# A change to a kernel

A Trainium2 kernel in raw Bass. Each change is traced through the code before it is run; then its result is given, and at the end why.

## The inputs

The reference program's inputs, by name, type and shape:

~~~text
x: float32 [32, 256, 256]
ctx_1024: float32 [32, 120, 256]
L0_attn_input_weights: float32 [256, 256]
L0_attn_xis: float32 [256]
L0_attn_proj_matrix: float32 [256, 256]
L0_xattn_Wq: float32 [256, 256]
L0_xattn_bq: float32 [256]
L0_xattn_Wk: float32 [256, 256]
L0_xattn_bk: float32 [256]
L0_xattn_Wv: float32 [256, 256]
L0_xattn_bv: float32 [256]
L0_xattn_Wo: float32 [256, 256]
L0_xattn_bo: float32 [256]
L0_ffn_cn_w1: float32 [256, 256]
L0_ffn_cn_b1: float32 [256]
L0_ffn_cn_w2: float32 [256, 128]
L0_ffn_cn_b2: float32 [128]
L0_ffn_cn_w3: float32 [128, 64]
L0_ffn_cn_b3: float32 [64]
L0_ffn_cn_w4: float32 [64, 1]
L0_ffn_cn_b4: float32 [1]
L0_ffn_gc_w1: float32 [256, 128]
L0_ffn_gc_b1: float32 [128]
L0_ffn_gc_w2: float32 [128, 64]
L0_ffn_gc_b2: float32 [64]
L0_ffn_gc_w3: float32 [64, 1]
L0_ffn_gc_b3: float32 [1]
L0_ffn_adaptive_range: float32 [1]
L1_attn_W_in: float32 [1024, 256]
L1_attn_conv_w: float32 [512, 1, 4]
L1_attn_conv_b: float32 [512]
L1_attn_A_log: float32 [512, 16]
L1_attn_D: float32 [512]
L1_attn_W_out: float32 [256, 512]
L1_ffn_router_w: float32 [256, 8]
L1_ffn_router_b: float32 [8]
L1_ffn_expert_w: float32 [8, 256, 256]
L1_ffn_expert_b: float32 [8, 256]
~~~

## The kernel

This version passes the check below. Parts that the changes do not touch are left out, as marked.

~~~python
from contextlib import ExitStack
import numpy as np
import concourse.bass as bass
from concourse import mybir
F32 = mybir.dt.float32
BF16 = mybir.dt.bfloat16
ALU = mybir.AluOpType
ACT = mybir.ActivationFunctionType
AX = mybir.AxisListType.X
P = 128
B, S, D = 32, 256, 256
KEYS = 120
HEADS, DK = 16, 16
NB = 2
G = B // NB
T = NB * S
NT = T // P
DC = D // P
# ... lines 19 to 21 left out
INNER, STATES, TAPS = 512, 16, 4
IC = INNER // P
PAD = TAPS - 1
# ... lines 25 to 31 stand in the diff
def scan_plan():
    plan = []
    for c in range(IC):
        for n in range(STATES):
            plan.append(("scan", c, n))
            if c and n == OUT_AFTER:
                plan.append(("out", c - 1, 0))
# ... lines 39 to 44 stand in the diff
                  ("conv_b", IC), ("D", IC), ("A_log", IC * STATES), ("parity", 2)]:
    COLUMNS[_name] = (sum(n for _, n in COLUMNS.values()), _n)
N_COLUMNS = sum(n for _, n in COLUMNS.values())
# ... lines 48 to 60 left out
class Signal:
    def __init__(self, sem, per, head=0):
        self.sem, self.per, self.head = sem, per, head
    def at(self, g, n):
        i, ahead = g if isinstance(g, tuple) else (0, g)
        return i * self.per + (ahead * self.per + n + self.head)
    def start_ahead(self, eng):
        eng.sem_inc(self.sem, self.head)
class Chain(Signal):
    def start(self, eng, g):
        self.eng, self.g, self.n = eng, g, 0
    def then(self, ins):
        self.n += 1
        return ins.then_inc(self.sem, 1)
    def settle(self, behind=0):
        self.eng.wait_ge(self.sem, self.at(self.g, self.n - behind))
# ... lines 77 to 79 left out
    def end(self):
        assert self.n == self.per, (self.n, self.per)
def program(nc, ins, out):
    nc.disable_value_cache = True
    with ExitStack() as ctx:
        def sb(name, shape, dt=F32):
            return ctx.enter_context(nc.sbuf_tensor(name, shape, dt))
        def sem(name, per=1, head=0):
            return Signal(ctx.enter_context(nc.semaphore(name)), per, head)
        def chain(name, per):
            return Chain(ctx.enter_context(nc.semaphore(name)), per)
        bank = [ctx.enter_context(nc.psum_tensor(f"bank{i}", [P, 512], F32)) for i in range(8)]
        W = {name: sb("w_" + name, list(shape)) for name, shape in WEIGHTS.items()}
        def col(name, k=0, rows=P):
            at = COLUMNS[name][0] + k
            return W["columns"][0:rows, at:at + 1]
# ... lines 96 to 101 left out
        wq, wk, wv, wo = (chunks(n, DC) for n in ("wq", "wk", "wv", "wo"))
        cn_w1, cn_w2, gc_w1 = (chunks(n, DC) for n in ("cn_w1", "cn_w2", "gc_w1"))
        winT, woutT = chunks("winT", DC), chunks("woutT", IC)
# ... lines 105 to 121 left out
        ctxT = sb("ctxT", [P, DC, NB * KEYS])
# ... lines 123 to 151 left out
        turn = qT[:, :, :].rearrange("p c (b s) -> p c b s", b=NB)
        xpad = sb("xpad", [P, IC, NB, PAD + S])
        xc = sb("xc", [P, IC, T])
        res = sb("res", [P, IC, T])
        soft = sb("soft", [P, IC, T])
        conv = delta = soft
# ... lines 158 to 200 left out
        n1, n2, n3 = Norm("ln1", x12, x12T), Norm("ln2", x12, x12T), Norm("ln3", x3, x3T, sum3)
        n4, n5, n6 = Norm("ln4", x45, x45T), Norm("ln5", x45, x45T), Norm("ln6", x6, None)
        x1b, acc = x12, x6
        loaded_w = sem("loaded_w")
        loaded_x = sem("loaded_x", 3 * 16)
# ... lines 206 to 216 left out
        feats_ready = sem("feats_ready", DC)
# ... lines 218 to 221 left out
        vals_ready = sem("vals_ready", NB)
        kmask_ready = sem("kmask_ready", DC * 2)
# ... lines 224 to 239 left out
        CYC = 3 * NB
        l1_psum = sem("l1_psum", CYC)
        l1_ready = sem("l1_ready", 2 * CYC)
        l2_psum = sem("l2_psum", CYC)
        l2_ready = sem("l2_ready", CYC)
        l3_psum = sem("l3_psum", CYC)
        l3_ready = sem("l3_ready", CYC)
        l4_psum = sem("l4_psum", CYC)
        gate_ready = sem("gate_ready", CYC)
        cyc_chain = chain("cyc_chain", 3 * CYC)
        z_ready = sem("z_ready", 2 * CYC)
        in_psum = sem("in_psum", 2 * IC)
        in_read = sem("in_read", 2 * IC)
# ... lines 253 to 260 stand in the diff
        decay_ready = sem("decay_ready", STEPS)
        scanned = chain("scanned", len(PLAN))
        ADDS = STATES - 1
# ... lines 264 to 267 left out
        uu_ready = sem("uu_ready", 1)
# ... lines 269 to 277 left out
        MOE = NT * EXPERTS // 2
        expert_ready = sem("expert_ready", MOE)
        acc_start = sem("acc_start", 2)
        expert_added = sem("expert_added", 2 * MOE, 1)
        def norm_add(v, n, g, parts):
            for half, (sub, resid) in enumerate(parts):
                v.wait_ge(n.sub_ready.sem, n.sub_ready.at(g, half + 1))
                v.tensor_tensor(out=n.sum[:, 2 * half:2 * half + 2, :], in0=sub, in1=resid,
                                op=ALU.add).then_inc(n.sum_ready.sem, 1)
# ... lines 287 to 297 left out
        def norm_rstd(a, n, g):
            a.wait_ge(n.var_ready.sem, n.var_ready.at(g, 1))
            a.activation(n.logv[:, :], n.mv[:, :, 1], ACT.Ln, bias=eps[:, :]).then_inc(n.log_ready.sem, 1)
            a.wait_ge(n.log_ready.sem, n.log_ready.at(g, 1))
            a.activation(n.rstd[:, :], n.logv[:, :], ACT.Exp, scale=-0.5).then_inc(n.rstd_ready.sem, 1)
        def norm_apply(v, n, g):
            v.wait_ge(n.rstd_ready.sem, n.rstd_ready.at(g, 1))
            for t in range(NT):
                v.tensor_scalar(n.x[:, t, :], n.sum[:, t, :], n.mv[:, t, 0:1], n.rstd[:, t:t + 1],
                                ALU.subtract, ALU.mult).then_inc(n.x_ready.sem, 1)
        def norm_turn(pe, n, g, banks):
            for c in range(DC):
                for t in range(NT):
                    pe.wait_ge(n.x_ready.sem, n.x_ready.at(g, t + 1))
                    last = pe.transpose(banks[c][:, t * P:(t + 1) * P], n.x[:, t, c * P:(c + 1) * P], ident[:, :])
                last.then_inc(n.turned.sem, 1)
        def norm_copy(a, n, g, banks):
            for c in range(DC):
                a.wait_ge(n.turned.sem, n.turned.at(g, c + 1))
                a.copy(n.xT[:, c, :], banks[c][:, :]).then_inc(n.xT_ready.sem, 1)
        def tiles(bank_, half=None):
            return bank_[:, :].rearrange("p (t d) -> p t d", t=2)
        SCORES = [bank[0], bank[1], bank[2], bank[5]]
        OUT12 = [bank[2], bank[0]]
# ... lines 322 to 327 stand in the diff
        @block.sync
        def _(sp):
# ... lines 330 to 332 left out
            def at(tensor, g):
                return tensor[g[0] + g[1]] if isinstance(g, tuple) else tensor[g]
            def load_front(g):
                sp.dma_start(x0T[:, :, :], at(ins["xT"], g)).then_inc(loaded_x.sem, 16)
                sp.dma_start(x0[:, :, :], at(ins["x"], g)).then_inc(loaded_x.sem, 16)
                sp.dma_start(ctxT[:, :, :], at(ins["ctxT"], g)).then_inc(loaded_x.sem, 16)
            def load_back(g):
                sp.dma_start(ctxTb[:, :, :], at(ins["ctxT"], g)).then_inc(loaded_ctx.sem, 16)
# ... lines 341 to 376 left out
        def _(pe):
            def mm(o, l, r, start, stop):
                return pe.matmul(o, l, r, start=start, stop=stop)
# ... lines 380 to 398 left out
            def project(g, n, ready, lhsT, rhs, k, banks):
                pe.wait_ge(ready.sem, ready.at(g, ready.per))
                for t in range(NT):
                    for c in range(k):
                        last = mm(banks[t // 2][:, t % 2 * D:t % 2 * D + D], lhsT[:, c, t * P:(t + 1) * P],
# ... lines 404 to 428 stand in the diff
            def scores(g, s0, s1):
                pe.wait_ge(vals_ready.sem, vals_ready.at(g, NB))
                pe.wait_ge(qT_ready.sem, qT_ready.at(g, DC))
                pe.wait_ge(kmask_ready.sem, kmask_ready.at(g, DC * 2))
                for u in range(2 * s0, 2 * s1, 2):
# ... lines 434 to 436 left out
                    for e in range(DC):
                        for r in (r0, r0 + 1):
                            last = mm(SCORES[r][:, e * 240:(e + 1) * 240],
                                      qT[r * 32:(r + 1) * 32, e, t * P:(t + 1) * P],
# ... lines 441 to 449 stand in the diff
                                        smax_hi[:, t, :, :, :].rearrange("p r a h -> p (r a h)"), ident16[:, :])
                last.then_inc(smaxT_psum.sem, 1)
            def weigh(g, s):
                b, pair = divmod(s, HEADS // 2)
# ... lines 454 to 505 left out
            def layer(g, n, s):
# ... lines 507 to 526 left out
                else:
                    pe.wait_ge(l3_ready.sem, l3_ready.at(g, s + 1))
                    mm(bank[b][:, 0:S], W["cn_w4"][:, :], h3[:, b, :], True, True).then_inc(l4_psum.sem, 1)
            def rotate_back(g, b):
                for t in (2 * b, 2 * b + 1):
                    pe.wait_ge(z_ready.sem, z_ready.at(g, 2 * (CYC - NB) + 2 * (t // 2) + 2))
                    for c in range(DC):
                        last = pe.transpose(OUT3[t // 2][:, t % 2 * D + c * P:t % 2 * D + (c + 1) * P],
# ... lines 535 to 556 stand in the diff
                              woutT[:, c, :], c == 0, c == IC - 1)
                    if t % 2 and c == IC - 1:
                        last.then_inc(n4.sub_ready.sem, 1)
            def gated_in(g):
                pe.wait_ge(n4.xT_ready.sem, n4.xT_ready.at(g, DC))
                pe.wait_ge(loaded_ctx.sem, loaded_ctx.at(g, 32))
                for b in range(NB):
                    for c in range(DC):
# ... lines 565 to 573 stand in the diff
                              ctxb[:, t // 2, :], True, True)
                    if t % 2:
                        last.then_inc(n5.sub_ready.sem, 1)
            def router(g):
                pe.wait_ge(n5.xT_ready.sem, n5.xT_ready.at(g, DC))
# ... lines 579 to 595 left out
            def experts(g, s0, s1):
                for s in range(s0, s1):
                    pair, t = s // NT, s % NT
                    if s >= 2:
                        pe.wait_ge(expert_added.sem, expert_added.at(g, added_after(s - 2)))
                    else:
                        pe.wait_ge(acc_start.sem, acc_start.at(g, 2))
                    for c in range(DC):
# ... lines 604 to 610 stand in the diff
                    rotate_back(m, 1)
# ... lines 612 to 660 stand in the diff
                    if f is not None:
                        attend(f, k, k + 1)
# ... lines 663 to 686 stand in the diff
                        if s >= NB:
                            layer(f, 1, s)
                        if s == 0:
# ... lines 690 to 702 stand in the diff
                    layer(f, 4, CYC - 1)
                    rotate_back(f, 0)
# ... lines 705 to 716 stand in the diff
                const_v.start(v, 0)
                for k in range(RING):
                    const_v.then(v.memset(a_ring[:, k, :, 0:1], 0.0))
                const_v.then(v.memset(xpad[:, :, :, 0:PAD], 0.0))
# ... lines 721 to 748 left out
                v.tensor_scalar(decay[:, :], decay[:, :], -1.0, None, ALU.mult).then_inc(const_v2.sem, 1)
                v.wait_ge(const_v2.sem, 7)
            def ln1_sum(g):
                v.wait_ge(loaded_x.sem, loaded_x.at(g, 48))
                norm_add(v, n1, g, [(tiles(OUT12[h]), x0[:, 2 * h:2 * h + 2, :]) for h in range(2)])
                norm_stats(v, n1, g)
            def values(g):
# ... lines 756 to 762 stand in the diff
                for u in range(2 * s0, 2 * s1):
                    t, r = divmod(u, 4)
                    v.wait_ge(scores_ready.sem, scores_ready.at(g, u + 1))
                    v.tensor_reduce(smax[:, t, :].rearrange("p (e r h) -> p r e h", e=DC, r=4)[:, r, :, :],
                                    SCORES[r][:, 0:480].rearrange("p (e h k) -> p e h k", e=DC, h=2),
                                    AX, ALU.max).then_inc(smax_ready.sem, 1)
# ... lines 769 to 796 left out
            def rotate(g, s):
# ... lines 798 to 807 left out
                v.tensor_tensor(out=z0, in0=z0, in1=turn[:, 0, b, :], op=ALU.add).then_inc(z_ready.sem, 1)
                v.tensor_tensor(out=z1, in0=z1, in1=turn[:, 1, b, :], op=ALU.subtract).then_inc(z_ready.sem, 1)
                if s == CYC - 1:
                    cyc_chain.end()
# ... lines 812 to 840 stand in the diff
                    if n == 0:
                        v.wait_ge(xc2_ready.sem, xc2_ready.at(g, c + 1))
                    if k >= HRING:
                        pc, pn = divmod(k - HRING, STATES)
# ... lines 845 to 855 left out
            def states(g, upto):
                if g is None:
                    return
                if scanned.n is None:
                    scanned.start(v, g)
                while scanned.n < upto:
                    step(g, *PLAN[scanned.n])
                if upto == len(PLAN):
# ... lines 864 to 870 stand in the diff
                v.tensor_tensor(out=uu[:, :], in0=MB[0][0:KEYS, :], in1=ug[:, :], op=ALU.mult)\
                    .then_inc(uu_ready.sem, 1)
            def ln5_sum(g):
                norm_add(v, n5, g, [(tiles(MB[h]), n4.x[:, 2 * h:2 * h + 2, :]) for h in range(2)])
# ... lines 875 to 914 left out
            def combine(g, s0, s1):
# ... lines 916 to 931 left out
            def ln6_stats(g):
# ... lines 933 to 942 left out
                n.chain.end()
            def ln6_apply(g):
                n = n6
                v.wait_ge(n.rstd_ready.sem, n.rstd_ready.at(g, 1))
# ... lines 947 to 967 stand in the diff
                    maxima(f, 2, 3)
                if b is not None:
                    route(b)
                states(m, 2)
# ... lines 972 to 981 left out
                if f is not None:
                    maxima(f, 5, 8)
                    negate_maxima(f)
                states(m, 8)
                if f is not None:
# ... lines 987 to 1052 stand in the diff
                a.preload_act_table_set("natural_log_exp_and_others")
            def setup():
                nat()
                a.wait_ge(loaded_w.sem, 16 * (len(W) + 1))
                at, n = COLUMNS["A_log"]
                a.activation(decay[:, :], W["columns"][:, at:at + n], ACT.Exp).then_inc(const_a.sem, 1)
# ... lines 1059 to 1064 left out
            def feat(g, r):
                a.wait_ge(dots_ready.sem, dots_ready.at(g, r + 1))
                a.activation(feats[:, r, :], bank[r][:, :], ACT.Exp, bias=rf_bias[:, r:r + 1])\
                    .then_inc(feats_ready.sem, 1)
            def keys(g):
                a.wait_ge(kT_psum.sem, kT_psum.at(g, 1))
# ... lines 1071 to 1077 stand in the diff
                for c in range(DC):
                    a.wait_ge(n2.turned.sem, n2.turned.at(g, c + 1))
                    for b in range(NB):
                        a.activation(n2.xT[:, c, b * S:(b + 1) * S], TURN[c][:, b * S:(b + 1) * S], ACT.Copy,
                                     accum_out=zsum[:, c, b:b + 1]).then_inc(n2.xT_ready.sem, 1)
            def queries(g):
                for e in range(DC):
                    a.wait_ge(q_psum.sem, q_psum.at(g, e + 1))
                    a.activation(qT[:, e, :], bank[2 - e][:, :], ACT.Identity, bias=col("bq", e))\
                        .then_inc(qT_ready.sem, 1)
# ... lines 1088 to 1111 left out
            def network(g, n, s):
                b = s % NB
                if n == 1:
                    a.wait_ge(l1_psum.sem, l1_psum.at(g, s + 1))
                    for r in range(2):
                        a.activation(h1[:, b, r, :], bank[b][:, r * S:(r + 1) * S], ACT.Gelu,
                                     bias=col("cn_b1", r)).then_inc(l1_ready.sem, 1)
# ... lines 1119 to 1126 left out
                else:
# ... lines 1128 to 1130 left out
                    a.activation(gate[:, b, :], bank[b][:, 0:S], ACT.Tanh, bias=half_b4[:, :], scale=0.5)\
# ... lines 1132 to 1155 stand in the diff
                    return
                for k in range(decays_done[0], upto):
                    c, n = divmod(k, STATES)
                    if n == 0:
                        a.wait_ge(delta_ready.sem, delta_ready.at(g, c + 1))
                    if n == (SQUARE_AT if c else 0):
                        if c:
                            a.wait_ge(scanned.sem, scanned.at(g, AFTER["scan", c - 1, STATES - 1]))
                        a.activation(xc2, xc[:, c, :], ACT.Square).then_inc(xc2_ready.sem, 1)
                    if k >= RING:
                        a.wait_ge(scanned.sem, scanned.at(g, AFTER["scan", (k - RING) // STATES,
                                                                   (k - RING) % STATES]))
# ... lines 1168 to 1171 left out
            def gated(g):
                a.preload_act_table_set("gelu_apprx_tanh_and_others")
                a.wait_ge(u_psum.sem, u_psum.at(g, 1))
                a.activation(ug[:, :], MB[0][0:KEYS, :], ACT.Gelu_apprx_tanh).then_inc(ug_ready.sem, 1)
            def route(g):
                a.wait_ge(logit_ready.sem, logit_ready.at(g, 1))
                a.activation(prob[:, :, :], logit[:, :, :], ACT.Exp).then_inc(prob_ready.sem, 1)
            def copy_weights(g):
                a.wait_ge(weight_turned.sem, weight_turned.at(g, 1))
# ... lines 1181 to 1224 stand in the diff
                        if k == 4:
                            invert_sums(f, 0)
# ... lines 1227 to 1236 stand in the diff
                if f is not None:
# ... lines 1238 to 1242 left out
                    for s in range(CYC):
# ... lines 1244 to 1246 left out
                            global_network(f, 3)
# ... lines 1248 to 1267 stand in the diff
                p.wait_ge(loaded_w.sem, 16 * (len(W) + 1))
                for c in range(DC):
                    p.tensor_tensor(out=rf_sq[:, c, :], in0=rfwT[:, c, :], in1=rfwT[:, c, :], op=ALU.mult)\
# ... lines 1271 to 1276 left out
            def norms(g):
                p.wait_ge(loaded_x.sem, loaded_x.at(g, 48))
                p.wait_ge(dots_ready.sem, dots_ready.at(g, 0))
                if g != 0:
                    p.wait_ge(ctxnT_ready.sem, ctxnT_ready.at(g, 0))
                sq_chain.start(p, g)
                for c in range(DC):
                    sq_chain.then(p.tensor_tensor(out=sq[:, c, :], in0=x0T[:, c, :], in1=x0T[:, c, :], op=ALU.mult))
                sq_chain.settle()
                sq_chain.end()
                p.tensor_tensor(out=sqsum[:, :], in0=sq[:, 0, :], in1=sq[:, 1, :], op=ALU.add)\
                    .then_inc(sqsum_ready.sem, 1)
            def add_bias(g):
                p.wait_ge(n1.turned.sem, n1.turned.at(g, DC))
# ... lines 1291 to 1302 stand in the diff
                        p.wait_ge(scanned.sem, scanned.at(g, AFTER["scan", c, n]))
                        if n > 1:
                            p.wait_ge(summed.sem, summed.at(g, c * ADDS + n - 1))
                        first = h_ring[:, (k - 1) % HRING, :] if n == 1 else total
                        p.tensor_tensor(out=total, in0=first, in1=h_ring[:, k % HRING, :], op=ALU.add)\
# ... lines 1308 to 1326 stand in the diff
    def rows_to_chunks(a):
# ... lines 1328 to 1386 left out
~~~

## The check

Each version is built for the chip and then run in the instruction-level simulator with its race detector on. The run must end, and the outputs must be finite and agree with the reference within bounds. A version can fail by a data race, a semaphore race, a deadlock, NaN or inf, wrong values, a read of memory that it has not written, or a refusal by the build. The simulator fills memory that was never written with NaN and refuses most reads of bytes that still belong to an earlier tile. The race detector takes semaphore waits and drains, with what follows from them, as order. Queue order serves between TensorE's matmuls and transposes, except in the row-tile case below; on another engine it does not order a compute instruction's write after an earlier compute instruction's read, whatever the distance. It also counts as data races, when nothing orders them, two engines on one PSUM bank and 32-partition quadrant, reads included; two matmuls from different row tiles of one tiling mode into one bank and quadrant; and two Pool instructions in which different Q7 cores both read or both write the same 16 partitions, the cores being counted from each operand's start partition. A wait on an engine's compute instruction covers its earlier compute instructions. Most reads of SBUF or PSUM bytes last written under another tensor's name are refused, padding included.

## Change 1, to the kernel above

~~~diff
--- before.py
+++ after.py
@@ -25,7 +25,7 @@
 EXPERTS = 8
 RFS = 256
 EPS = 1e-5
-RING = 8
+RING = 12
 HRING = 6
 OUT_AFTER = 4
 SQUARE_AT = 4
@@ -39,6 +39,7 @@
     return plan + [("out", IC - 1, 0)]
 PLAN = scan_plan()
 AFTER = {step: k + 1 for k, step in enumerate(PLAN)}
+BEFORE_COUPLING = AFTER["scan", (IC * STATES - RING - 1) // STATES, (IC * STATES - RING - 1) % STATES]
 COLUMNS = {}
 for _name, _n in [("xis", DC), ("bq", DC), ("bk", DC), ("cn_b1", 2), ("cn_b2", 1), ("cn_b3", 1), ("cn_b4", 1),
                   ("gc_b1", 1), ("gc_b2", 1), ("gc_b3", 1), ("range", 1), ("sign", 1), ("conv_w", IC * TAPS),
@@ -253,8 +254,9 @@
         conv_chain = chain("conv_chain", IC * (TAPS - 1))
         conv_ready = sem("conv_ready", IC)
         xc_ready = sem("xc_ready", IC)
-        exp_ready = sem("exp_ready", 1)
-        soft_ready = sem("soft_ready", 1)
+        exp_ready = sem("exp_ready", IC)
+        soft_ready = sem("soft_ready", IC)
+        kept_ready = sem("kept_ready", 1)
         xc2_ready = sem("xc2_ready", IC)
         delta_ready = sem("delta_ready", IC)
         STEPS = IC * STATES
@@ -322,6 +324,7 @@
         OUT3 = [bank[2], bank[4]]
         TURN = [bank[4], bank[5]]
         MB = [bank[6], bank[7]]
+        IN = [bank[4 + j % 2 if j < IC else 4][:, :] for j in range(2 * IC)]
         def added_after(s):
             return 4 * (s // 2) + 3 + s % 2
         block = ctx.enter_context(nc.Block())
@@ -404,25 +407,27 @@
                                   rhs[:, c, :], c == 0, c == k - 1)
                     if t % 2:
                         last.then_inc(n.sub_ready.sem, 1)
-            def key_values(g):
-                pe.wait_ge(feats_ready.sem, feats_ready.at(g, DC))
+            def keys(g, f):
+                pe.wait_ge(loaded_x.sem, loaded_x.at(g, 48))
+                if f is not None:
+                    pe.wait_ge(n2.xT_ready.sem, n2.xT_ready.at(f, DC * NB))
                 for e in range(DC):
                     for c in range(DC):
-                        last = mm(bank[1][:, e * 240:(e + 1) * 240], wk[:, c, e * P:(e + 1) * P], ctxT[:, c, :],
+                        last = mm(bank[4][:, e * 240:(e + 1) * 240], wk[:, c, e * P:(e + 1) * P], ctxT[:, c, :],
                                   c == 0, c == DC - 1)
                 last.then_inc(kT_psum.sem, 1)
-                pe.wait_ge(n1.sum_ready.sem, n1.sum_ready.at(g, 2))
+            def values(g, f):
+                if f is not None:
+                    pe.wait_ge(n2.sum_ready.sem, n2.sum_ready.at(f, 2))
                 for b in range(NB):
                     for c in range(DC):
-                        last = mm(bank[0][0:KEYS, b * D:(b + 1) * D], ctxT[:, c, b * KEYS:(b + 1) * KEYS],
+                        last = mm(bank[2][0:KEYS, b * D:(b + 1) * D], ctxT[:, c, b * KEYS:(b + 1) * KEYS],
                                   wv[:, c, :], c == 0, c == DC - 1)
                 last.then_inc(v_psum.sem, 1)
             def queries(g):
                 pe.wait_ge(n1.xT_ready.sem, n1.xT_ready.at(g, DC))
                 pe.wait_ge(n1.sum_ready.sem, n1.sum_ready.at(g, 2))
                 for e in range(DC):
-                    if e == 1:
-                        pe.wait_ge(kmask_ready.sem, kmask_ready.at(g, DC * 2))
                     for c in range(DC):
                         last = mm(bank[2 - e][:, :], wq[:, c, e * P:(e + 1) * P], n1.xT[:, c, :], c == 0, c == DC - 1)
                     last.then_inc(q_psum.sem, 1)
@@ -441,9 +446,11 @@
                                       kmask[r * 32:(r + 1) * 32, t // 2, e, :, :], True, True)
                             if e:
                                 last.then_inc(scores_ready.sem, 1)
-            def turn_maxima(g):
+            def turn_maxima(g, m):
                 pe.wait_ge(hi_ready.sem, hi_ready.at(g, 1))
                 pe.wait_ge(n1.xT_ready.sem, n1.xT_ready.at(g, DC))
+                if m is not None:
+                    pe.wait_ge(in_read.sem, in_read.at(m, 2 * IC))
                 smaxT_bank = bank[4][:, 0:T // 2].bitcast(BF16)
                 for t in range(NT):
                     last = pe.transpose(smaxT_bank[:, t * P:(t + 1) * P],
@@ -535,22 +542,22 @@
                                             n2.xT[:, c, t * P:(t + 1) * P], ident[:, :])
                     if t % 2:
                         last.then_inc(n3.sub_ready.sem, 1)
-            def mamba_in(g, b, j0, j1):
+            def mamba_in(g, f, j0, j1):
                 if j0 == 0:
                     pe.wait_ge(n3.xT_ready.sem, n3.xT_ready.at(g, DC))
+                if j0 == IC and f is not None:
+                    pe.wait_ge(n1.xT_ready.sem, n1.xT_ready.at(f, DC))
                 for j in range(j0, j1):
-                    if j == 1 and b is not None:
-                        pe.wait_ge(uu_ready.sem, uu_ready.at(b, 1))
                     if j >= 2:
-                        pe.wait_ge(in_read.sem, in_read.at(g, j - 1))
+                        pe.wait_ge(in_read.sem, in_read.at(g, j if j >= IC else j - 1))
                     for c in range(DC):
-                        last = mm(MB[(j + 1) % 2][:, :], winT[:, c, j * P:(j + 1) * P], n3.xT[:, c, :], c == 0, c == DC - 1)
+                        last = mm(IN[j], winT[:, c, j * P:(j + 1) * P], n3.xT[:, c, :], c == 0, c == DC - 1)
                     last.then_inc(in_psum.sem, 1)
-            def mamba_out(g, b, k0, k1):
+            def mamba_out(g, k0, k1):
                 for k in range(k0, k1):
                     t, c = divmod(k, IC)
-                    if k == 0 and b is not None:
-                        pe.wait_ge(expert_added.sem, expert_added.at(b, 2 * MOE))
+                    if k == 0:
+                        pe.wait_ge(expert_added.sem, expert_added.at(g, 0))
                     if t == 0:
                         pe.wait_ge(scanned.sem, scanned.at(g, AFTER["out", c, 0]))
                     last = mm(MB[t // 2][:, t % 2 * D:t % 2 * D + D], yT[:, c, t // 2, t % 2 * P:t % 2 * P + P],
@@ -565,9 +572,7 @@
                         last = mm(MB[0][0:KEYS, b * S:(b + 1) * S], ctxTb[:, c, b * KEYS:(b + 1) * KEYS],
                                   n4.xT[:, c, b * S:(b + 1) * S], c == 0, c == DC - 1)
                 last.then_inc(u_psum.sem, 1)
-            def gated_out(g, m):
-                if m is not None:
-                    pe.wait_ge(in_read.sem, in_read.at(m, 2 * IC))
+            def gated_out(g):
                 pe.wait_ge(uu_ready.sem, uu_ready.at(g, 1))
                 for t in range(NT):
                     last = mm(MB[t // 2][:, t % 2 * D:t % 2 * D + D], uu[:, t * P:(t + 1) * P],
@@ -604,7 +609,7 @@
                         last = mm(MB[s % 2][:, :], n5.xT[:, c, t * P:(t + 1) * P],
                                   expert_w[:, c, pair * 2 * D:(pair + 1) * 2 * D], c == 0, c == DC - 1)
                     last.then_inc(expert_ready.sem, 1)
-            def turn(f, m, b):
+            def turn(f, m, b, nxt):
                 if f is not None:
                     rfs(f, 0)
                 if m is not None:
@@ -612,49 +617,56 @@
                 if f is not None:
                     rfs(f, 1)
                 if b is not None:
-                    norm_turn(pe, n4, b, MB)
+                    mamba_out(b, 0, 8)
+                if m is not None:
+                    norm_turn(pe, n3, m, TURN)
+                if b is not None:
+                    mamba_out(b, 8, 16)
+                if m is not None:
+                    mamba_in(m, f, 0, IC)
                 if f is not None:
                     if m is not None:
                         pe.wait_ge(n3.sum_ready.sem, n3.sum_ready.at(m, 2))
+                    else:
+                        pe.wait_ge(vals_ready.sem, vals_ready.at(f, NB))
+                        pe.wait_ge(kmask_ready.sem, kmask_ready.at(f, DC * 2))
                     project(f, n1, feats_ready, feats, rf_out, DC, OUT12)
                 if b is not None:
+                    norm_turn(pe, n4, b, MB)
                     gated_in(b)
-                if m is not None:
-                    norm_turn(pe, n3, m, TURN)
-                if f is not None:
-                    key_values(f)
-                if m is not None:
-                    mamba_in(m, b, 0, IC)
-                if f is not None:
+                if f is not None:
+                    if m is not None:
+                        pe.wait_ge(in_read.sem, in_read.at(m, IC))
                     norm_turn(pe, n1, f, TURN)
-                if m is not None:
-                    mamba_in(m, b, IC, 2 * IC)
-                if f is not None:
                     queries(f)
-                if b is not None:
-                    gated_out(b, m)
-                if f is not None:
                     scores(f, 0, 2)
                 if b is not None:
+                    gated_out(b)
+                if f is not None:
+                    scores(f, 2, 3)
+                if b is not None:
                     norm_turn(pe, n5, b, MB)
                 if f is not None:
-                    scores(f, 2, 3)
+                    scores(f, 3, 4)
                 if b is not None:
                     router(b)
                 if f is not None:
-                    scores(f, 3, 4)
+                    scores(f, 4, 5)
                 if b is not None:
                     turn_weights(b)
-                if f is not None:
-                    scores(f, 4, 5)
+                if m is not None:
+                    mamba_in(m, f, IC, IC + 1)
                 if b is not None:
                     expert_bias(b)
-                if f is not None:
-                    scores(f, 5, 8)
+                for j in range(3):
+                    if f is not None:
+                        scores(f, 5 + j, 6 + j)
+                    if m is not None:
+                        mamba_in(m, f, IC + 1 + j, IC + 2 + j)
                 if b is not None:
                     experts(b, 0, 1)
                 if f is not None:
-                    turn_maxima(f)
+                    turn_maxima(f, m)
                 if b is not None:
                     experts(b, 1, 2)
                 for k in range(NB * HEADS // 2 + 2):
@@ -663,24 +675,19 @@
                     if b is not None and k % 2 and k < 17:
                         experts(b, 2 + k // 2, 3 + k // 2)
                 if b is not None:
-                    experts(b, 10, 11)
-                if b is not None:
-                    experts(b, 11, 12)
+                    experts(b, 10, 12)
                 if f is not None:
                     project(f, n2, ctxnT_ready, ctxnT, wo, DC, OUT12)
                 if b is not None:
-                    experts(b, 12, 14)
+                    experts(b, 12, 13)
                 if f is not None:
                     norm_turn(pe, n2, f, TURN)
                 if b is not None:
-                    experts(b, 14, 15)
+                    experts(b, 13, 14)
                 if f is not None:
                     layer(f, 1, 0)
                     glob(f, 1)
                     layer(f, 1, 1)
-                if b is not None:
-                    experts(b, 15, 16)
-                if f is not None:
                     glob(f, 2)
                 for s in range(CYC):
                     if f is not None:
@@ -690,13 +697,14 @@
                             glob(f, 3)
                         else:
                             layer(f, 4, s - 1)
-                    out = 4 * (s - 1) if m is not None and 1 <= s < 5 else None
-                    if out is not None:
-                        mamba_out(m, b, out, out + 2)
+                    if s == 1 and nxt is not None:
+                        keys(nxt, f)
+                    if s == 2 and nxt is not None:
+                        values(nxt, f)
                     if f is not None:
                         layer(f, 2, s)
-                    if out is not None:
-                        mamba_out(m, b, out + 2, out + 4)
+                    if b is not None and s in (1, 2):
+                        experts(b, 13 + s, 14 + s)
                     if f is not None:
                         layer(f, 3, s)
                 if f is not None:
@@ -705,12 +713,15 @@
             setup()
             dots_ready.start_ahead(pe)
             pe.wait_ge(const_a.sem, 1 + DC)
-            turn(0, None, None)
-            turn(1, 0, None)
-            with pe.Fori(0, G - 2) as i:
-                turn((i, 2), (i, 1), (i, 0))
-            turn(None, G - 1, G - 2)
-            turn(None, None, G - 1)
+            keys(0, None)
+            values(0, None)
+            turn(0, None, None, 1)
+            turn(1, 0, None, 2)
+            with pe.Fori(0, G - 3) as i:
+                turn((i, 2), (i, 1), (i, 0), (i, 3))
+            turn(G - 1, G - 2, G - 3, None)
+            turn(None, G - 1, G - 2, None)
+            turn(None, None, G - 1, None)
         @block.vector
         def _(v):
             def setup():
@@ -756,7 +767,7 @@
                 v.wait_ge(v_psum.sem, v_psum.at(g, 1))
                 for b in range(NB):
                     v.tensor_tensor(out=vals[:, b, :, 0:DK],
-                                    in0=bank[0][0:KEYS, b * D:(b + 1) * D].rearrange("p (h d) -> p h d", h=HEADS),
+                                    in0=bank[2][0:KEYS, b * D:(b + 1) * D].rearrange("p (h d) -> p h d", h=HEADS),
                                     in1=row("bv")[0:KEYS, :].rearrange("p (h d) -> p h d", h=HEADS),
                                     op=ALU.add).then_inc(vals_ready.sem, 1)
             def maxima(g, s0, s1):
@@ -812,29 +823,30 @@
             def ln3_sum(g):
                 norm_add(v, n3, g, [(tiles(OUT3[h]), n2.x[:, 2 * h:2 * h + 2, :]) for h in range(2)])
                 norm_stats(v, n3, g)
-            def convolve(g):
-                conv_chain.start(v, g)
-                for c0 in range(0, IC, 2):
-                    v.wait_ge(in_read.sem, in_read.at(g, c0 + 2))
-                    for k in range(TAPS):
-                        for c in range(c0, c0 + 2):
-                            o = conv[:, c, :].rearrange("p (b s) -> p b s", b=NB)
-                            x = xpad[:, c, :, k:k + S]
-                            w = col("conv_w", c * TAPS + k)
-                            if k:
-                                conv_chain.settle(1)
-                            if k == 0:
-                                step = v.tensor_scalar(o, x, w, None, ALU.mult)
-                            else:
-                                step = v.scalar_tensor_tensor(out=o, in0=x, scalar=w, in1=o, op0=ALU.mult,
-                                                              op1=ALU.add)
-                            if k < TAPS - 1:
-                                conv_chain.then(step)
-                            else:
-                                step.then_inc(conv_ready.sem, 1)
-                                if c == c0:
-                                    conv_chain.settle()
-                conv_chain.end()
+            def convolve(g, c0):
+                if c0 == 0:
+                    conv_chain.start(v, g)
+                v.wait_ge(in_read.sem, in_read.at(g, c0 + 2))
+                for k in range(TAPS):
+                    for c in range(c0, c0 + 2):
+                        o = conv[:, c, :].rearrange("p (b s) -> p b s", b=NB)
+                        x = xpad[:, c, :, k:k + S]
+                        w = col("conv_w", c * TAPS + k)
+                        if k:
+                            conv_chain.settle(1)
+                        if k == 0:
+                            step = v.tensor_scalar(o, x, w, None, ALU.mult)
+                        else:
+                            step = v.scalar_tensor_tensor(out=o, in0=x, scalar=w, in1=o, op0=ALU.mult,
+                                                          op1=ALU.add)
+                        if k < TAPS - 1:
+                            conv_chain.then(step)
+                        else:
+                            step.then_inc(conv_ready.sem, 1)
+                            if c == c0:
+                                conv_chain.settle()
+                if c0 + 2 == IC:
+                    conv_chain.end()
             def step(g, what, c, n):
                 k = c * STATES + n
                 if what == "scan":
@@ -864,7 +876,8 @@
                     scanned.end()
                     scanned.n = None
             def ln4_sum(g):
-                norm_add(v, n4, g, [(tiles(MB[h]), n3.x[:, 2 * h:2 * h + 2, :]) for h in range(2)])
+                v.wait_ge(kept_ready.sem, kept_ready.at(g, 1))
+                norm_add(v, n4, g, [(tiles(MB[h]), n4.x[:, 2 * h:2 * h + 2, :]) for h in range(2)])
                 norm_stats(v, n4, g)
             def gated(g):
                 v.wait_ge(ug_ready.sem, ug_ready.at(g, 1))
@@ -947,21 +960,23 @@
                 for t in range(NT):
                     v.tensor_scalar(n.x[:, t, :], acc[:, t, :], n.mv[:, t, 0:1], n.rstd[:, t:t + 1],
                                     ALU.subtract, ALU.mult).then_inc(n.x_ready.sem, 1)
-            def turn_(f, m, b):
+            def turn_(f, m, b, nxt):
+                if b is not None:
+                    ln4_sum(b)
+                    norm_apply(v, n4, b)
+                if m is not None:
+                    convolve(m, 0)
                 if f is not None:
                     ln1_sum(f)
                     norm_apply(v, n1, f)
+                if m is not None:
+                    convolve(m, 2)
                 if b is not None:
                     gated(b)
                 if f is not None:
-                    values(f)
-                if m is not None:
-                    convolve(m)
+                    maxima(f, 0, 2)
                 if b is not None:
                     ln5_sum(b)
-                if f is not None:
-                    maxima(f, 0, 2)
-                if b is not None:
                     norm_apply(v, n5, b)
                 states(m, 1)
                 if f is not None:
@@ -987,66 +1002,65 @@
                     copy_maxima(f)
                 if b is not None:
                     combine(b, 0, 2)
-                states(m, 17)
+                states(m, 14)
                 if b is not None:
                     combine(b, 2, 4)
-                states(m, 26)
+                states(m, 21)
                 if f is not None:
                     normalize_context(f, 0)
                 if b is not None:
                     combine(b, 4, 6)
-                states(m, 34)
+                states(m, 28)
                 if b is not None:
                     combine(b, 6, 8)
-                states(m, 42)
+                states(m, 35)
                 if b is not None:
                     combine(b, 8, 10)
-                states(m, 44)
+                states(m, 38)
                 if f is not None:
                     normalize_context(f, 1)
-                states(m, 48)
+                states(m, 43)
                 if b is not None:
                     combine(b, 10, 12)
-                states(m, 52)
+                states(m, 46)
                 if f is not None:
                     ln2_sum(f)
-                states(m, 53)
+                states(m, 47)
                 if f is not None:
                     norm_apply(v, n2, f)
                 if b is not None:
                     combine(b, 12, 14)
-                states(m, 58)
-                if b is not None:
-                    combine(b, 14, 16)
-                states(m, len(PLAN) - 1)
+                states(m, BEFORE_COUPLING)
                 if f is not None:
                     global_base(f)
                 for s in range(CYC):
+                    states(m, BEFORE_COUPLING + 3 + 2 * s)
                     if f is not None:
                         rotate(f, s)
-                    if s == 0:
-                        states(m, len(PLAN))
-                    if b is not None and s == 3:
+                    if nxt is not None and s == 1:
+                        values(nxt)
+                    if b is not None and s == 2:
+                        combine(b, 14, 16)
+                    if b is not None and s == 4:
                         ln6_stats(b)
-                    if m is not None and s == CYC - 2:
-                        ln4_sum(m)
-                if m is not None:
-                    norm_apply(v, n4, m)
+                states(m, len(PLAN))
                 if f is not None:
                     ln3_sum(f)
+                if b is not None:
+                    ln6_apply(b)
                 if f is not None:
                     norm_apply(v, n3, f)
-                if b is not None:
-                    ln6_apply(b)
             scanned.n = None
             setup()
             expert_added.start_ahead(v)
-            turn_(0, None, None)
-            turn_(1, 0, None)
-            with v.Fori(0, G - 2) as i:
-                turn_((i, 2), (i, 1), (i, 0))
-            turn_(None, G - 1, G - 2)
-            turn_(None, None, G - 1)
+            values(0)
+            turn_(0, None, None, 1)
+            turn_(1, 0, None, 2)
+            with v.Fori(0, G - 3) as i:
+                turn_((i, 2), (i, 1), (i, 0), (i, 3))
+            turn_(G - 1, G - 2, G - 3, None)
+            turn_(None, G - 1, G - 2, None)
+            turn_(None, None, G - 1, None)
         @block.scalar
         def _(a):
             def nat():
@@ -1071,7 +1085,7 @@
                 for e in range(DC):
                     for k in range(2):
                         a.activation(kmask[:, :, e, k, :],
-                                     bank[1][:, e * 240:(e + 1) * 240].rearrange("p (b j) -> p b j", b=NB),
+                                     bank[4][:, e * 240:(e + 1) * 240].rearrange("p (b j) -> p b j", b=NB),
                                      ACT.Identity, bias=kbias[:, e, k:k + 1], scale=col("parity", k))\
                             .then_inc(kmask_ready.sem, 1)
             def copy_and_sum(g):
@@ -1132,24 +1146,30 @@
                         .then_inc(gate_ready.sem, 1)
             def mamba_in(g, j0, j1):
                 for j in range(j0, j1):
-                    if j == IC:
-                        a.preload_act_table_set("silu_and_others")
                     a.wait_ge(in_psum.sem, in_psum.at(g, j + 1))
-                    src = MB[(j + 1) % 2][:, :]
                     if j < IC:
-                        a.copy(xpad[:, j, :, PAD:PAD + S], src.rearrange("p (b s) -> p b s", b=NB))\
+                        a.copy(xpad[:, j, :, PAD:PAD + S], IN[j].rearrange("p (b s) -> p b s", b=NB))\
                             .then_inc(in_read.sem, 1)
                     else:
-                        a.activation(res[:, j - IC, :], src, ACT.Silu).then_inc(in_read.sem, 1)
-            def silu_conv(g):
-                for c in range(IC):
+                        a.activation(res[:, j - IC, :], IN[j], ACT.Silu).then_inc(in_read.sem, 1)
+            def silu():
+                a.preload_act_table_set("silu_and_others")
+            def silu_conv(g, c0, c1):
+                for c in range(c0, c1):
                     a.wait_ge(conv_ready.sem, conv_ready.at(g, c + 1))
                     a.activation(xc[:, c, :], conv[:, c, :], ACT.Silu, bias=col("conv_b", c)).then_inc(xc_ready.sem, 1)
-            def softplus(g):
-                a.wait_ge(xc_ready.sem, xc_ready.at(g, IC))
-                a.activation(soft[:, :, :], xc[:, :, :], ACT.Exp, scale=-1.0).then_inc(exp_ready.sem, 1)
-                a.wait_ge(exp_ready.sem, exp_ready.at(g, 1))
-                a.activation(soft[:, :, :], soft[:, :, :], ACT.Ln, bias=1.0).then_inc(soft_ready.sem, 1)
+            def softplus(g, c0, c1):
+                for c in range(c0, c1):
+                    a.wait_ge(xc_ready.sem, xc_ready.at(g, c + 1))
+                    a.activation(soft[:, c, :], xc[:, c, :], ACT.Exp, scale=-1.0).then_inc(exp_ready.sem, 1)
+                for c in range(c0, c1):
+                    a.wait_ge(exp_ready.sem, exp_ready.at(g, c + 1))
+                    a.activation(soft[:, c, :], soft[:, c, :], ACT.Ln, bias=1.0).then_inc(soft_ready.sem, 1)
+            def keep(g, b):
+                if b is not None:
+                    a.wait_ge(acc_start.sem, acc_start.at(b, 2))
+                a.wait_ge(n3.x_ready.sem, n3.x_ready.at(g, NT))
+                a.copy(n4.x[:, :, :], n3.x[:, :, :]).then_inc(kept_ready.sem, 1)
             decays_done = [0]
             def decays(g, upto):
                 if g is None:
@@ -1181,44 +1201,54 @@
                 a.copy(weightT[:, :], MB[1][0:EXPERTS, :]).then_inc(weightT_ready.sem, 1)
             def gelu():
                 a.preload_act_table_set("gelu_and_others")
-            def turn_(f, m, b):
+            def turn_(f, m, b, nxt):
                 if f is not None:
                     feat(f, 0)
                     feat(f, 1)
                 if m is not None:
                     norm_rstd(a, n3, m)
+                    norm_copy(a, n3, m, TURN)
+                    mamba_in(m, 0, 2)
+                if b is not None:
+                    norm_rstd(a, n4, b)
+                if m is not None:
+                    mamba_in(m, 2, IC)
                 if b is not None:
                     norm_copy(a, n4, b, MB)
                 if f is not None:
                     norm_rstd(a, n1, f)
+                if m is not None:
+                    silu()
+                    silu_conv(m, 0, 2)
+                if f is not None:
+                    norm_copy(a, n1, f, TURN)
+                if m is not None:
+                    silu_conv(m, 2, IC)
+                if f is not None:
+                    queries(f)
                 if b is not None:
                     gated(b)
-                if m is not None:
-                    norm_copy(a, n3, m, TURN)
-                if f is not None:
-                    keys(f)
-                if m is not None:
-                    mamba_in(m, 0, IC)
-                if f is not None:
-                    norm_copy(a, n1, f, TURN)
-                if m is not None:
-                    mamba_in(m, IC, 2 * IC)
-                    silu_conv(m)
                 nat()
-                if f is not None:
-                    queries(f)
-                if m is not None:
-                    softplus(m)
+                if m is not None:
+                    softplus(m, 0, 2)
+                decays(m, 4)
                 if b is not None:
                     norm_rstd(a, n5, b)
                     norm_copy(a, n5, b, MB)
+                if m is not None:
+                    softplus(m, 2, IC)
                 decays(m, 6)
                 if b is not None:
                     route(b)
                 decays(m, 8)
                 if b is not None:
                     copy_weights(b)
-                for k, ahead in enumerate((11, 15, 21, 25, 29, 31, 38, 42)):
+                decays(m, 12)
+                if m is not None:
+                    silu()
+                    mamba_in(m, IC, 2 * IC)
+                    nat()
+                for k, ahead in enumerate((12, 16, 20, 24, 28, 31, 36, 40)):
                     decays(m, ahead)
                     if f is not None:
                         softmax(f, 2 * k, 2 * k + 2)
@@ -1227,10 +1257,12 @@
                 if f is not None:
                     invert_sums(f, 1)
                 decays(m, 46)
+                if m is not None:
+                    keep(m, b)
+                decays(m, 50)
+                if f is not None:
+                    norm_rstd(a, n2, f)
                 decays(m, 54)
-                if f is not None:
-                    norm_rstd(a, n2, f)
-                decays(m, 56)
                 if f is not None:
                     copy_and_sum(f)
                 decays(m, STEPS)
@@ -1248,20 +1280,22 @@
                         else:
                             network(f, 4, s - 1)
                         network(f, 2, s)
+                        if nxt is not None and s == 1:
+                            keys(nxt)
                         network(f, 3, s)
                     network(f, 4, CYC - 1)
                     nat()
-                if m is not None:
-                    norm_rstd(a, n4, m)
                 if b is not None:
                     norm_rstd(a, n6, b)
             setup()
-            turn_(0, None, None)
-            turn_(1, 0, None)
-            with a.Fori(0, G - 2) as i:
-                turn_((i, 2), (i, 1), (i, 0))
-            turn_(None, G - 1, G - 2)
-            turn_(None, None, G - 1)
+            keys(0)
+            turn_(0, None, None, 1)
+            turn_(1, 0, None, 2)
+            with a.Fori(0, G - 3) as i:
+                turn_((i, 2), (i, 1), (i, 0), (i, 3))
+            turn_(G - 1, G - 2, G - 3, None)
+            turn_(None, G - 1, G - 2, None)
+            turn_(None, None, G - 1, None)
         @block.gpsimd
         def _(p):
             def setup():
@@ -1291,12 +1325,14 @@
                 p.tensor_tensor(out=x1b[:, :, :], in0=n1.x[:, :, :], in1=row("bo").unsqueeze(1).to_broadcast([P, NT, D]),
                                 op=ALU.add).then_inc(x1b_ready.sem, 1)
             def deltas(g):
-                p.wait_ge(soft_ready.sem, soft_ready.at(g, 1))
                 for c in range(IC):
+                    p.wait_ge(soft_ready.sem, soft_ready.at(g, c + 1))
                     p.tensor_tensor(out=delta[:, c, :], in0=xc[:, c, :], in1=soft[:, c, :], op=ALU.add)\
                         .then_inc(delta_ready.sem, 1)
-            def add_states(g):
+            def add_states(g, nxt):
                 for c in range(IC):
+                    if c == IC - 1 and nxt is not None:
+                        norms(nxt)
                     total = ysum[:, c % 2, :]
                     for n in range(1, STATES):
                         k = c * STATES + n
@@ -1308,19 +1344,22 @@
                             .then_inc(summed.sem, 1)
                     p.wait_ge(summed.sem, summed.at(g, (c + 1) * ADDS))
                     p.tensor_tensor(out=total, in0=total, in1=res[:, c, :], op=ALU.mult).then_inc(scaled.sem, 1)
-            def turn_(f, m):
-                if f is not None:
-                    norms(f)
+            def turn_(f, m, nxt):
+                if f is not None:
                     add_bias(f)
                 if m is not None:
                     deltas(m)
-                    add_states(m)
+                    add_states(m, nxt)
+                elif nxt is not None:
+                    norms(nxt)
             setup()
-            turn_(0, None)
-            turn_(1, 0)
-            with p.Fori(0, G - 2) as i:
-                turn_((i, 2), (i, 1))
-            turn_(None, G - 1)
+            norms(0)
+            turn_(0, None, 1)
+            turn_(1, 0, 2)
+            with p.Fori(0, G - 3) as i:
+                turn_((i, 2), (i, 1), (i, 3))
+            turn_(G - 1, G - 2, None)
+            turn_(None, G - 1, None)
 def host_arrays(x, ctx_1024, **w):
     x, c = np.asarray(x), np.asarray(ctx_1024)
     w = {k: np.asarray(a) for k, a in w.items()}
~~~

### Trace

1. Hunks in order.
- `RING` 8→12: `a_ring` slots. `BEFORE_COUPLING` is new.
- `exp_ready`, `soft_ready` count IC per group; `kept_ready` is new; `IN` puts mamba inputs on banks 4/5, then bank 4 alone.
- PE: `keys` to bank 4, `values` to bank 2, one group ahead; `turn_maxima` waits `in_read`; `mamba_out` moves one turn later; the turn is reordered.
- Vector: `values` reads bank 2, `convolve` is split, `ln4_sum` opens the next turn and reads `n4.x`; new state budgets.
- Scalar: split softplus, `keep`, late second half of `mamba_in`, `keys(nxt)`.
- Pool: per-chunk deltas, `norms(nxt)` inside `add_states`.
- Every printed loop becomes Fori(0, G-3) plus a peeled turn; sync is unchanged.

2. Loop counts. G=16. Turns are f=0, f=1, i=0..12 giving f=2..14, then f=15, then two drains. `(i, 3)` reaches 15. Pool has the same sequence less the last drain. Each group gets each piece once.

3. Does `BEFORE_COUPLING` fit the ring? 64-12-1=51 is c=3, n=3. Two outs precede it, so its index is 53 and AFTER is 54. `decays(m, STEPS)` has its last k=63 wait for k=51, AFTER 54, which `states(m, BEFORE_COUPLING)` reaches. The plan has 68 steps; `+3+2*s` at s=5 is 67, so `scanned` is closed only by the final call. Consistent.

4. Can `SQUARE_AT` deadlock the new budgets? The square for c=1 is made at decay k=20 and needs AFTER 16; vector has only done 14 before `combine(b, 2, 4)`. That combine needs experts 2 and 3, issued after attend 1 and 3, whose softmax comes in scalar trips 0 and 1 (decays 12, 16). Trip 3 (24) then meets `states(m, 21)`. For c=2, decay 36 is in trip 7 and needs AFTER 33; vector is inside `states(m, 35)` with k≤31 available. Expert 8 needs additions already made by `combine(b, 6, 8)`. For c=3, `decays(m, 54)` needs AFTER 50; vector at 47 passes `norm_apply(v, n2, f)`, whose rstd precedes decays 54, then `combine(b, 12, 14)`, whose expert 13 follows `norm_turn` n2. No cycle.

5. Start of a turn. PE issues `mamba_out(b, 0, 8)`, n3 turn, `mamba_out(b, 8, 16)`, `mamba_in` 0..3. Scalar copies n3, reads inputs 0 and 1, then does n4 rstd; vector does `ln4_sum(b)`, n4 apply, `convolve(m, 0)`. Vector's n3 apply at the previous turn's tail waits for `norm_rstd(a, n3, m)`, which needs the dots of rfs; PE issues those earlier. Each wait points backwards.

6. Is `yT` overwritten too soon? The out steps' writes for m are on vector after `ln4_sum(b)`, which waits both `n4.sub_ready` increments and so all mamba_out matmuls. MB before mamba_out: `expert_added.at(b, 0)` is b·2·MOE+1, the value after the previous group's last addition with head 1; for b=0 it is 1 from `start_ahead`. Closed for these writes.

7. `keep` copies `n3.x` to `n4.x`, which share `x45` with n5. It waits `acc_start.at(b, 2)`; PE's n5 transposes are covered by scalar's earlier n5 copy. `n3.x` is rewritten by vector only after the next `norm_rstd` n3, later on scalar than `keep`. `kept_ready` guards `ln4_sum`. Ordered.

8. Does Pool read `res` before Silu writes it? The product waits only on `summed`. That follows scan n=15, whose decay 15 is issued on scalar after `mamba_in(m, IC, 2 * IC)`, since only 12 decays precede it. A wait on that decay covers the earlier Silu writes. Closed through `scanned`.

9. Banks 4 and 5. `mamba_in` j=1 follows `n3.xT_ready`; n1 turn follows `in_read.at(m, IC)`; j=4 waits `n1.xT_ready` and in_read 4, j=5 waits 5. `scores` uses 0, 1, 2, 5, disjoint from bank 4. `turn_maxima` waits for 2·IC reads. `keys(nxt)` waits `n2.xT_ready`. `rotate_back(f, 0)` writes only bank 2, after z_ready on vector behind `values(nxt)`; `rotate_back(m, 1)` writes bank 4 behind gates made after scalar's `keys`. `project` n1 on bank 2 is guarded by `n3.sum_ready`, or by `vals_ready` when m is None. The Trainium skill says two engines on one bank and quadrant collide, reads included; the printed waits separate these. The bank of `glob` is not printed.

10. Pool `norms(nxt)` waits `ctxnT_ready` of f. Vector gives `normalize_context(f, 1)` after state 38, while Pool stops before k=49; HRING=6 lets vector pass state 54 (k=51). `sq` had the same guard in the old turn 1, where no states came between. No cycle.

11. The sync waits are left out. `values` lost its `n1.sum_ready` wait, so `v_psum` no longer implies that x0 was read. Whether `load_front` waits for x0's reader separately is undecided here. The loads must now arrive within the preceding turn.

12. Prologue: `keys(0)` on scalar reads `kbias` with `kT_psum` as the printed wait. PE's `keys(0, None)` follows const_a 1+DC and its own setup. Formerly scalar had passed a wait on vector's n1 statistics before this read. If vector writes `kbias`, only a wait in the unprinted setups orders it now. The writer of `kbias` and those waits are left out, so nothing is concluded.

13. Space and setup counts: four more `a_ring` slots. The dtype, the total and the per-count of `const_v` are unprinted; the memset loop uses `RING`.

14. Forecast: no printed line shows a fault. The riskiest new access is `n4.x` being overwritten a turn early, closed by `acc_start.at(b, 2)` and `kept_ready`. The residual danger is a race at an unprinted wait: `kbias` in the prologue, or x0's reload. A pass is expected, with a data race as the main alternative.

Verdict before the run: it passes the check (chance of passing: 64 in 100).

### Result

The version passed the check. It also gave the right result on a Trainium2 chip.

## Why change 1 passed

A near version failed with a data race:

~~~text
PsumBankConflict: PSUM bank conflict (core 0): PE WRITE(bank2) and the earlier DVE READ(bank2) both use PSUM bank 2, partitions 0-31, and nothing orders them: the earlier instruction is DVE instruction #34 and engine PE is only synchronized with DVE instructions through #32.
Prior Instruction I-3093 : DVE TensorTensor out=[dt.float32@vals_set+512:[[1024, 120], [32, 16], [1, 16]]] in=[dt.float32@bank2_set+256:[[512, 120], [1, 256]], dt.float32@w_rows_set+256:[[784, 120], [1, 256]]] op=AluOpType.add  update:S[vals_ready]++1
[cut]
~~~

From that version to this one (the hunks that bear on the fault; one other is left out):

~~~diff
--- before.py
+++ after.py
@@ -628,4 +628,7 @@
                     if m is not None:
                         pe.wait_ge(n3.sum_ready.sem, n3.sum_ready.at(m, 2))
+                    else:
+                        pe.wait_ge(vals_ready.sem, vals_ready.at(f, NB))
+                        pe.wait_ge(kmask_ready.sem, kmask_ready.at(f, DC * 2))
                     project(f, n1, feats_ready, feats, rf_out, DC, OUT12)
                 if b is not None:
~~~

The easiest place to break was the first turn's reuse of bank 2. `keys`/`values` now run a group ahead and `values` uses `bank[2]`, while `project(f, n1, ...)` writes `OUT12 = [bank[2], bank[0]]`. Vector's `values(0)` reads that bank in two `tensor_tensor` instructions. When `m` exists, PE waits `n3.sum_ready.at(m, 2)`: in the previous turn Vector issues `values(nxt)` at `s == 1` and `ln3_sum(f)` later, so that wait covers the reads. Turn 0 has `m` None, and only the added `else` with `vals_ready.at(f, NB)` closes it.

The near version lacks this branch. Its message names the earlier access: `vals_set+512` from `bank2_set+256`, which is the `b == 1` half of `values`, with PE "only synchronized with DVE instructions through #32" against #34. The PE writer is cut; likely it is `project` of group 0. The other wait added, on `kmask_ready`, appears redundant there: Scalar issues `keys(0)` before the `feat` instructions whose `feats_ready` PE awaits. That wait alone was not run.

The rule comes from the message and the check, and the PSUM page of the Trainium skill agrees: two engines on one bank and quadrant collide, reads included, unless ordered.

The trace in hindsight. Step 9 decided it: `project` on bank 2 is "guarded by `n3.sum_ready`, or by `vals_ready` when m is None", the line whose absence broke the near version. The recounts hold: G=16 with i from 0 to 12; `BEFORE_COUPLING` 54; 68 plan steps; decays 20, 36 and 52 needing 16, 33 and 50. Steps 11, 12 and 13 rested on left-out lines: x0's reload, the writer of `kbias`, and the space and setup counts. The pass settles all three for the simulator, and the chip gave the right result too.

To carry over. When a producer moves a group ahead into another PSUM bank, check the bank's next writer in the peeled first turn, where the wait that covers the reader in later turns may sit under a condition that is false.
